# A change to a kernel

A Trainium2 kernel in Tile for eight cores. Each change is traced through the code before it is run; then its result is given, and at the end why.

## The inputs

From the reference program:

~~~python
kernel_name = 'mk_adaln_d1_jaxref_r8_c9245c'
~~~

The reference program's inputs, by name, type and shape, before any split over the cores:

~~~text
L0_attn_x: bfloat16 [4, 256, 256]
L0_attn_Wq: bfloat16 [256, 256]
L0_attn_bq: bfloat16 [256]
L0_attn_Wk: bfloat16 [256, 256]
L0_attn_bk: bfloat16 [256]
L0_attn_Wv: bfloat16 [256, 256]
L0_attn_bv: bfloat16 [256]
L0_attn_Wo: bfloat16 [256, 256]
L0_attn_bo: bfloat16 [256]
L0_ffn_router_weight: bfloat16 [64, 256]
L0_ffn_gate_up_proj: bfloat16 [64, 256, 192]
L0_ffn_down_proj: bfloat16 [64, 96, 256]
L0_c: bfloat16 [4, 256]
L0_wmod: bfloat16 [256, 1536]
~~~

## The kernel

This version passes the check below.

~~~python
import numpy as np
import ml_dtypes
import concourse.bass as bass
import concourse.tile as tile
from concourse import mybir
from concourse.libnrt import PhysicalAddress, get_dma_mask_from_physical, logical_to_physical_core_id
BF = mybir.dt.bfloat16
F32 = mybir.dt.float32
ACT = mybir.ActivationFunctionType
ALU = mybir.AluOpType
AX = mybir.AxisListType
ET = mybir.EngineType
GROUP = [list(range(8))]
def input_shard_spec():
    return {
        "L0_attn_x": (("core_a", "core_b"), None, None),
        "L0_c": (("core_a", "core_b"), None),
    }
def _tables():
    bf = ml_dtypes.bfloat16
    i = np.arange(128)
    ident = np.eye(128)
    tri = np.where(i[None, :] <= i[:, None], 0.0, -1e30)
    ltri = (i[:, None] < i[None, :]).astype(np.float64)
    blk = np.zeros((128, 128))
    blk[i, i // 16] = 1.0
    blk[i, 24 + i // 16] = 1.0
    cst = np.concatenate([tri, tri.T, ltri, -ident, blk, i[:, None] <= i[None, :]], axis=1)
    inv = 1.0 / 10000.0 ** (np.arange(8, dtype=np.float32) / np.float32(8))
    fr = np.arange(256, dtype=np.float32)[:, None] * inv[None, :]
    d = np.arange(128) % 16
    sgn = np.where(np.arange(128) % 2 == 0, -1.0, 1.0)[:, None]
    cos = np.cos(fr)[:, d // 2].T * 0.5
    sin = np.sin(fr)[:, d // 2].T * 0.5 * sgn
    par = (np.arange(128) // 16) % 2
    trig = np.zeros((2, 128, 1024))
    for hf in range(2):
        ca, sa = cos[:, hf * 128:hf * 128 + 128], sin[:, hf * 128:hf * 128 + 128]
        ms = [(par == e)[:, None] for e in range(2)]
        trig[hf] = np.concatenate([ca, cos[:, 0:128], sa, sin[:, 0:128]] + [t_ * m for m in ms for t_ in (ca, sa)], axis=1)
    core = np.zeros((8, 128, 16), np.float32)
    for p in range(8):
        core[p, :, 0] = 0.0 if p % 2 else -1e30
        core[p, :, 1:9] = (np.arange(8) < p)[None, :]
        core[p, :, 9] = p % 2
    return ident.astype(bf), cst.astype(bf), trig.astype(bf), core
def kernel(tc: tile.TileContext, ins: dict, outs: list) -> None:
    nc = tc.nc
    x, c = ins["L0_attn_x"], ins["L0_c"]
    wmod = ins["L0_wmod"]
    out = outs[0]
    id_np, cst_np, trig_np, core_np = _tables()
    id_d = nc.inline_tensor(id_np, name="k_id")
    cst_d = nc.inline_tensor(cst_np, name="k_cst")
    trig_d = nc.inline_tensor(trig_np, name="k_trig")
    core_d = nc.inline_tensor(core_np, name="k_core")
    V, A, P, G, SP = nc.vector, nc.scalar, nc.tensor, nc.gpsimd, nc.sync
    with tc.sbuf_pool(name="sb", bufs=1) as sb, tc.psum_pool(name="ps", bufs=6) as pp, tc.psum_pool(name="p1", bufs=1) as p1, \
            tc.sbuf_pool(name="wk", bufs=3) as wk, \
            tc.manual_schedule(engines={ET.PE, ET.Activation, ET.DVE, ET.Pool, ET.SP}):
        def bank(shape, dt=F32, name="pb"):
            return pp.tile(shape, dt, name=name, tag="bank")
        def S(shape, dt, name):
            return sb.tile(shape, dt, name=name)
        xb = S([128, 2, 256], BF, "xb")
        ident_t = S([128, 128], BF, "ident")
        ident = ident_t[:]
        crow = S([1, 256], BF, "crow")
        wnat = {nm: S([128, 2, 256], BF, "n" + nm) for nm in ("Wq", "Wk", "Wv", "Wo")}
        wm = S([128, 2, 1536], BF, "wm")
        cst = S([128, 6, 128], BF, "cst")
        trig = S([128, 1024], BF, "trig")
        trigk = trig[:, 0:512].rearrange("p (r t) -> p r t", r=2)
        trigq = trig[:, 512:1024].rearrange("p (s r t) -> p s r t", s=2, r=2)
        core = S([128, 16], F32, "core")
        rnat = S([64, 256], BF, "rnat")
        brow = S([2, 256], BF, "brow")
        bro2 = S([2, 256], BF, "bro2")
        brw2 = S([2, 256], BF, "brw2")
        def wsrc(nm):
            return ins["L0_attn_" + nm][:, :].rearrange("(k p) f -> p k f", p=128)
        zt = S([128, 512], BF, "zt")
        V.memset(zt[:], 0.0)
        ones = S([128, 128], BF, "ones")
        V.memset(ones[:], 1.0)
        mhalf = S([128, 1], F32, "mhalf")
        G.memset(mhalf[:], -0.5)
        warm = S([1, 1], F32, "warm")
        A.dma_start(out=crow[:], in_=c[:, :])
        A.dma_start(out=ident, in_=id_d[:, :])
        A.activation(warm[:], zt[0:1, 0:1], ACT.Tanh)
        A.dma_start(out=brow[0:1, :], in_=ins["L0_attn_bk"][:].unsqueeze(0))
        A.dma_start(out=brow[1:2, :], in_=ins["L0_attn_bq"][:].unsqueeze(0))
        SP.dma_start(out=xb[:, 0, :], in_=x[0, 0:128, :])
        SP.dma_start(out=xb[:, 1, :], in_=x[0, 128:256, :])
        SP.dma_start(out=wnat["Wq"][:], in_=wsrc("Wq"))
        SP.dma_start(out=wm[:, :, 0:512], in_=wmod[:, 0:512].rearrange("(k p) f -> p k f", p=128))
        G.dma_start(out=wnat["Wk"][:], in_=wsrc("Wk"))
        G.dma_start(out=bro2[0:1, :], in_=ins["L0_attn_bv"][:].unsqueeze(0))
        vpid = V.partition_id()
        xown = xb[:, bass.ds(vpid % 2, 1), :].squeeze(1)
        pid = SP.partition_id()
        SP.dma_start(out=trig[:], in_=trig_d[bass.ds(pid % 2, 1), :, :].squeeze(0))
        SP.dma_start(out=cst[:], in_=cst_d[:, :].rearrange("p (a b) -> p a b", a=6))
        SP.dma_start(out=wnat["Wv"][:], in_=wsrc("Wv"))
        SP.dma_start(out=core[:], in_=core_d[bass.ds(pid, 1), :, :].squeeze(0))
        SP.dma_start(out=wm[:, :, 512:1536], in_=wmod[:, 512:1536].rearrange("(k p) f -> p k f", p=128))
        SP.dma_start(out=wnat["Wo"][:], in_=wsrc("Wo"))
        SP.dma_start(out=rnat[:], in_=ins["L0_ffn_router_weight"][:, :])
        fy = p1.tile([128, 512], F32, name="fy", tag="y")
        def filler(n, fb=fy):
            for _ in range(n):
                P.matmul(fb[:], zt[:, 0:128], zt[:], start=True, stop=True)
        gu_d = ins["L0_ffn_gate_up_proj"]
        dn_d = ins["L0_ffn_down_proj"]
        NL = 8
        eg = 64 // NL
        gu = [S([128, eg, 2, 2, 96], BF, f"gu{g}") for g in range(NL)]
        dn = S([128, 48, 256], BF, "dn")
        dv = dn_d.rearrange("e i h -> (e i) h").rearrange("(j p) h -> p j h", p=128)
        def load_gu(eng, g):
            eng.dma_start(out=gu[g][:].rearrange("p e k w i -> p e (k w i)"), in_=gu_d[g * eg:(g + 1) * eg, :, :].rearrange("e (p k) f -> p e (k f)", k=2))
        for g in range(NL - 1):
            load_gu(SP, g)
        def load_dn(eng, a, b):
            eng.dma_start(out=dn[:, a:b, :], in_=dv[:, a:b, :])
        load_dn(SP, 0, 12)
        tri, triT, ltri, nident, blk, keep = (cst[:, i, :] for i in range(6))
        xh = S([128, 2, 256], BF, "xh")
        st = S([128, 3, 6], F32, "st")
        mv = S([128, 3, 2], F32, "mv")
        rs = S([128, 3], F32, "rs")
        ve = S([128, 3], F32, "ve")
        def stats(i, src):
            V.bn_stats(st[:, i, :], src)
            V.bn_aggr(mv[:, i, :], st[:, i, :])
            V.tensor_scalar(ve[:, i:i + 1], mv[:, i, 1:2], 1e-5, None, ALU.add)
            G.tensor_tensor(rs[:, i:i + 1], ve[:, i:i + 1], mhalf[:], ALU.pow)
        filler(5)
        stats(1, xb[:, 0, :])
        cps = bank([128, 2], F32, "cps")
        for k in range(2):
            P.matmul(cps[:, k:k + 1], crow[0:1, k * 128:(k + 1) * 128], ones[0:1, 0:1], start=True, stop=True)
        filler(2)
        cth = S([128, 2], F32, "cth")
        A.activation(cth[:], cps[:], ACT.Tanh, scale=0.5)
        cs2 = S([128, 2], F32, "cs2")
        csf = S([128, 2], F32, "csf")
        csb = S([128, 2, 2], BF, "csb")
        stats(0, xown)
        V.scalar_tensor_tensor(cs2[:], cth[:], 1.0, cps[:], ALU.add, ALU.mult)
        V.tensor_scalar(csb[:, :, 0], cs2[:], 0.5, None, ALU.mult)
        G.tensor_scalar(csf[:], cs2[:], 0.5, None, ALU.mult)
        G.tensor_tensor(csb[:, :, 1], csf[:], csb[:, :, 0], ALU.subtract)
        V.tensor_scalar(xh[:, 1, :], xb[:, 0, :], mv[:, 1, 0:1], rs[:, 1:2], ALU.subtract, ALU.mult)
        V.tensor_scalar(xh[:, 0, :], xown, mv[:, 0, 0:1], rs[:, 0:1], ALU.subtract, ALU.mult)
        b2 = brow[:].rearrange("r (a two) -> r a two", two=2)
        s2 = brw2[:].rearrange("r (a two) -> r a two", two=2)
        G.tensor_copy(s2[:, :, 0], b2[:, :, 1])
        G.tensor_copy(s2[:, :, 1], b2[:, :, 0])
        G.dma_start(out=bro2[1:2, :], in_=ins["L0_attn_bo"][:].unsqueeze(0))
        wT = {nm: S([128, 2, 256], BF, "T" + nm) for nm in ("Wk", "Wq")}
        wR = {nm: S([128, 2, 256], BF, "R" + nm) for nm in ("Wk", "Wq")}
        def wtr(nm):
            ps = bank([128, 2, 256], BF, "t" + nm)
            for o in range(2):
                for k in range(2):
                    P.transpose(ps[:, k, o * 128:(o + 1) * 128], wnat[nm][:, o, k * 128:(k + 1) * 128], ident)
            A.copy(wT[nm][:], ps[:])
            pv = ps[:].rearrange("p k (a two) -> p (k a) two", two=2)
            rv = wR[nm][:].rearrange("p k (a two) -> p (k a) two", two=2)
            A.copy(rv[:, :, 0], pv[:, :, 1])
            A.copy(rv[:, :, 1], pv[:, :, 0])
        mps = p1.tile([128, 12], F32, name="mps", tag="o")
        modc = S([128, 12], F32, "modc")
        def mod_mm(j, base, step, parts=1, dst=mps):
            n = 2 * parts
            for i in range(n):
                k, q = divmod(i, parts)
                P.matmul(dst[:, j:j + 1], wm[:, k, base:base + 127 * step + 1:step], csb[:, k, q:q + 1], start=(i == 0), stop=(i == n - 1))
        wtr("Wk")
        wtr("Wq")
        hps = bank([128, 2, 2, 128], BF, "hps")
        hT = S([128, 2, 2, 128], BF, "hT")
        for b in (1, 0):
            for k in range(2):
                P.transpose(hps[:, k, b, :], xh[:, b, k * 128:(k + 1) * 128], ident)
        for j in range(4):
            mod_mm(j, j * 128, 1)
        V.tensor_copy(modc[:, 0:2], mps[:, 0:2])
        V.tensor_scalar(modc[:, 2:4], mps[:, 2:4], 1.0, None, ALU.add)
        for k in range(2):
            V.tensor_scalar(hT[:, k], hps[:, k], modc[:, 2 + k:3 + k], modc[:, k:k + 1], ALU.mult, ALU.add)
        bps = bank([128, 2, 4], BF, "bps")
        for k in range(2):
            P.transpose(bps[:, k, 0:2], brow[:, k * 128:(k + 1) * 128], ident[0:2, 0:2])
            P.transpose(bps[:, k, 2:4], brw2[:, k * 128:(k + 1) * 128], ident[0:2, 0:2])
        bcol = S([128, 2, 4], F32, "bcol")
        V.tensor_copy(bcol[:], bps[:])
        qx = S([128, 2, 2, 128], BF, "qx")
        kT = S([128, 2, 2, 128], BF, "kT")
        def qk_mm(t):
            os = slice(t * 128, t * 128 + 128)
            kps = bank([128, 2, 256], F32, f"kps{t}")
            qps = bank([128, 2, 128], F32, f"qps{t}")
            for k in range(2):
                for r, w_ in enumerate((wT, wR)):
                    P.matmul(kps[:, r, :], w_["Wk"][:, k, os], hT[:, k].rearrange("p b t -> p (b t)"), start=(k == 0 and r == 0), stop=(k == 1), skip_group_check=True)
            for r, w_ in enumerate((wT, wR)):
                for k in range(2):
                    P.matmul(qps[:, r, :], w_["Wq"][:, k, os], hT[:, k, 0, :], start=(k == 0), stop=(k == 1))
            return kps, qps
        def qk_rope(t, kps, qps):
            qb = wk.tile([128, 2, 128], BF, name=f"qb{t}", tag="qb")
            kt = wk.tile([128, 2, 256], BF, name=f"kt{t}", tag="kt")
            if t == 0:
                for r in range(2):
                    V.scalar_tensor_tensor(kt[:, r, :], kps[:, r, :], bcol[:, t, 2 * r:2 * r + 1], trigk[:, r, :], ALU.add, ALU.mult)
            else:
                kb = wk.tile([128, 2, 256], BF, name=f"kb{t}", tag="kb")
                for r in range(2):
                    A.activation(kb[:, r, :], kps[:, r, :], ACT.Identity, bias=bcol[:, t, 2 * r:2 * r + 1])
                V.tensor_tensor(kt[:], kb[:], trigk, ALU.mult)
            for r in range(2):
                A.activation(qb[:, r, :], qps[:, r, :], ACT.Identity, bias=bcol[:, t, 2 * r + 1:2 * r + 2])
            V.tensor_tensor(kT[:, t].rearrange("p b t -> p (b t)"), kt[:, 0, :], kt[:, 1, :], ALU.add)
            qt = wk.tile([128, 2, 2, 128], BF, name=f"qt{t}", tag="qt")
            V.tensor_tensor(qt[:], qb[:].unsqueeze(1).broadcast_to([128, 2, 2, 128]), trigq, ALU.mult)
            V.tensor_tensor(qx[:, t], qt[:, :, 0, :], qt[:, :, 1, :], ALU.add)
        kq0 = qk_mm(0)
        kq1 = qk_mm(1)
        qk_rope(0, *kq0)
        qk_rope(1, *kq1)
        psv = bank([128, 2, 256], BF, "wtv")
        for o in range(2):
            for k in range(2):
                P.transpose(psv[:, k, o * 128:(o + 1) * 128], wnat["Wv"][:, o, k * 128:(k + 1) * 128], ident)
        wvT = S([128, 2, 256], BF, "wvT")
        A.copy(wvT[:], psv[:])
        filler(5)
        woS = S([128, 2, 256], BF, "woS")
        dgs = S([128, 4, 128], BF, "dgs")
        vx = S([128, 2, 16, 17], BF, "vx")
        G.memset(vx[:, 0, :, 16:17], 1.0)
        G.tensor_copy(vx[:, 1, :, 16], core[:, 9:10].broadcast_to([128, 16]))
        def v_mm(b):
            for k in range(2):
                P.matmul(vps[:, b, :], hT[:, k, b, :], wvT[:, k, :], start=(k == 0), stop=(k == 1))
        m4 = S([128, 2, 2, 2, 2, 2], F32, "m4")
        def pass1(t, pr):
            sps = [bank([128, 2, 2, 128], F32, f"sp{t}{pr}{r}") for r in range(2)]
            for s in range(2):
                for r in range(2):
                    rg = 2 * pr + r
                    rows = slice(32 * rg, 32 * rg + 32)
                    P.matmul(sps[r][:, s].rearrange("p b t -> p (b t)"), qx[rows, t, s, :], kT[rows, t].rearrange("p b t -> p (b t)"), start=(s == 0), stop=False, tile_position=(32 * rg, 0), skip_group_check=True)
            for r in range(2):
                P.matmul(sps[r][:, :, 0, :], ident, tri.unsqueeze(1).broadcast_to([128, 2, 128]), start=False, stop=True, skip_group_check=True)
            for r in range(2):
                V.tensor_reduce(m4[:, t, pr, r], sps[r][:], AX.X, ALU.max)
        mpad = [S([128, 128], BF, f"mpad{t}") for t in range(2)]
        mT = [S([128, 128], BF, f"mT{t}") for t in range(2)]
        for t in range(2):
            G.memset(mpad[t][:], 0.0)
        def mmax(t):
            mv_ = m4[:, t].rearrange("p a r s b -> p (a r) s b")
            mp4 = mpad[t][:].rearrange("p (r j) -> p r j", r=4)
            V.scalar_tensor_tensor(mp4[:, :, 0:2], mv_[:, :, :, 1], core[:, 0:1], mv_[:, :, :, 0], ALU.add, ALU.max)
            V.tensor_scalar(mp4[:, :, 2:4], mp4[:, :, 0:2], core[:, 0:1], None, ALU.subtract)
        def mtr(t):
            mtp = bank([128, 128], BF, f"mtp{t}")
            P.transpose(mtp[:], mpad[t][:], ident)
            V.tensor_copy(mT[t][:], mtp[:])
        pT = S([128, 2, 4, 2, 2, 128], BF, "pT")
        def pass2(t, pr):
            sps = [bank([128, 2, 2, 128], F32, f"st{t}{pr}{r}") for r in range(2)]
            for b in range(2):
                for s in range(2):
                    for r in range(2):
                        rg = 2 * pr + r
                        rows = slice(32 * rg, 32 * rg + 32)
                        P.matmul(sps[r][:, b, s, :], kT[rows, t, b, :], qx[rows, t, s, :], start=(b == 0 and s == 0), stop=False, tile_position=(32 * rg, 0), skip_group_check=True)
            for b in range(2):
                for s in range(2):
                    for r in range(2):
                        rg = 2 * pr + r
                        rows = slice(32 * rg, 32 * rg + 32)
                        col = 32 * rg + 2 * b + s
                        P.matmul(sps[r][:, b, s, :], nident[rows, col:col + 1].broadcast_to([32, 128]), mT[t][rows, :], start=False, stop=False, tile_position=(32 * rg, 0), skip_group_check=True)
            for r in range(2):
                rg = 2 * pr + r
                P.matmul(sps[r][:, 0], ident, triT.unsqueeze(1).broadcast_to([128, 2, 128]), start=False, stop=True, skip_group_check=True)
                A.activation(pT[:, t, rg].rearrange("p b s q -> p (b s q)"), sps[r][:].rearrange("p b s q -> p (b s q)"), ACT.Exp)
        def direct(t, pr, masked):
            sps = [bank([128, 2, 2, 128], F32, f"sd{t}{pr}{r}") for r in range(2)]
            for b in range(2):
                for s in range(2):
                    for r in range(2):
                        rg = 2 * pr + r
                        rows = slice(32 * rg, 32 * rg + 32)
                        P.matmul(sps[r][:, b, s, :], kT[rows, t, b, :], qx[rows, t, s, :], start=(b == 0 and s == 0), stop=not masked, tile_position=(32 * rg, 0), skip_group_check=True)
            for r in range(2):
                rg = 2 * pr + r
                if masked:
                    P.matmul(sps[r][:, 0], ident, triT.unsqueeze(1).broadcast_to([128, 2, 128]), start=False, stop=True, skip_group_check=True)
                A.activation(pT[:, t, rg].rearrange("p b s q -> p (b s q)"), sps[r][:].rearrange("p b s q -> p (b s q)"), ACT.Exp)
        def mask(t, pr):
            pv = pT[:, t, 2 * pr:2 * pr + 2, 0]
            V.tensor_tensor(pv, pv, keep.unsqueeze(1).unsqueeze(1).broadcast_to([128, 2, 2, 128]), ALU.mult)
        sq = S([128, 2, 4, 128], BF, "sq")
        mx2 = S([16, 2], F32, "mx2")
        okt = S([16, 1], BF, "okt")
        oki = S([1, 1], mybir.dt.int32, "oki")
        ops_ = []
        rec = S([128, 16], F32, "rec")
        ob = S([128, 16, 16], BF, "ob")
        oT = S([128, 2, 128], BF, "oT")
        def av_mm(t):
            ops_.append(p1.tile([128, 8, 17], F32, name="ops0", tag="o") if t == 0 else bank([128, 8, 17], F32, "ops1"))
            for rg in range(4):
                for s in range(2):
                    h = t * 8 + rg * 2 + s
                    for b in range(2):
                        P.matmul(ops_[t][:, h - 8 * t, :], pT[:, t, rg, b, s, :], vx[:, b, h, :], start=(b == 0), stop=(b == 1))
        def av_rec(t):
            hs = slice(8 * t, 8 * t + 8)
            V.reciprocal(rec[:, hs], ops_[t][:, :, 16])
        def av_norm(t):
            hs = slice(8 * t, 8 * t + 8)
            V.tensor_tensor(ob[:, hs, :], ops_[t][:, :, 0:16], rec[:, hs].unsqueeze(2).broadcast_to([128, 8, 16]), ALU.mult)
        def av_flip(t):
            otp = bank([128, 128], BF, f"otp{t}")
            P.transpose(otp[:], ob[:, 8 * t:8 * t + 8, :].rearrange("p h d -> p (h d)"), ident)
            V.tensor_copy(oT[:, t, :], otp[:])
        for t, eng in ((0, G), (1, V)):
            eng.tensor_tensor(sq[:, t, 2:4, :], kT[:, t], kT[:, t], ALU.mult)
            eng.tensor_tensor(sq[:, t, 0:2, :], qx[:, t], qx[:, t], ALU.mult)
        direct(0, 0, False)
        direct(0, 1, False)
        for j in range(4):
            mod_mm(4 + j, (512 if j < 2 else 1280) + (j % 2) * 128, 1, parts=2)
        filler(1)
        sg4 = S([128, 4], F32, "sg4")
        ab4 = S([128, 4], F32, "ab4")
        gcol = S([128, 4], F32, "gcol")
        V.tensor_scalar(sg4[:], mps[:, 4:8], 0.0, -0.5, ALU.is_ge, ALU.add)
        V.scalar_tensor_tensor(ab4[:], sg4[:], 4.0, mps[:, 4:8], ALU.mult, ALU.mult)
        V.scalar_tensor_tensor(gcol[:], ab4[:], 0.5, sg4[:], ALU.max, ALU.mult)
        nb = bank([16, 3, 128], F32, "nb")
        for t in range(2):
            for i in range(2):
                P.matmul(nb[:, 0, :], blk[:, 16 * t:16 * t + 16], sq[:, t, i, :], start=(t == 0 and i == 0), stop=(t == 1), skip_group_check=True)
            P.matmul(nb[:, 1:3, :], blk[:, 16 * t:16 * t + 16], sq[:, t, 2:4, :], start=False, stop=(t == 1), skip_group_check=True)
        V.tensor_reduce(mx2[:, 0:1], nb[:, 0, :], AX.X, ALU.max)
        V.tensor_reduce(mx2[:, 1:2], nb[:, 1:3, :], AX.XY, ALU.max)
        V.tensor_scalar(okt[:], mx2[:, 0:1], mx2[:, 1:2], 6400.0, ALU.mult, ALU.is_le)
        mask(0, 0)
        direct(1, 0, False)
        vps = bank([128, 2, 256], F32, "vps")
        v_mm(0)
        v_mm(1)
        mask(0, 1)
        direct(1, 1, True)
        okp = bank([1, 2], F32, "okp")
        P.matmul(okp[:, 0:1], ones[0:16, 0:1], okt[:], start=True, stop=True)
        V.tensor_copy(vx[:, 0, :, 0:16], vps[:, 0].rearrange("p (h d) -> p h d", h=16))
        V.tensor_copy(oki[:], okp[:, 0:1])
        V.tensor_scalar(vx[:, 1, :, 0:16], vps[:, 1].rearrange("p (h d) -> p h d", h=16), core[:, 9:10], None, ALU.mult)
        mask(1, 0)
        for o in range(2):
            G.tensor_scalar(woS[:, o, :], wnat["Wo"][:, o, :], gcol[:, o:o + 1], None, ALU.mult)
        wops = bank([128, 2, 256], BF, "wops")
        for o in range(2):
            for k in range(2):
                P.transpose(wops[:, k, o * 128:(o + 1) * 128], woS[:, o, k * 128:(k + 1) * 128], ident)
        bps2 = bank([128, 2, 2], BF, "bps2")
        for k in range(2):
            P.transpose(bps2[:, k, :], bro2[:, k * 128:(k + 1) * 128], ident[0:2, 0:2])
        woT = S([128, 2, 256], BF, "woT")
        A.copy(woT[:], wops[:])
        bcb = S([128, 2, 2], BF, "bcb")
        A.copy(bcb[:], bps2[:])
        for o in range(4):
            G.tensor_scalar(dgs[:, o, :], ident, gcol[:, o:o + 1], None, ALU.mult)
        identf = S([128, 128], F32, "identf")
        G.tensor_copy(identf[:], ident)
        corb = S([1, 8], BF, "corb")
        G.tensor_copy(corb[:], core[0:1, 1:9])
        fin = S([128, 8, 256], BF, "fin")
        engs = (ET.PE, ET.Activation, ET.DVE)
        nok = nc.values_load(oki[0:1, 0:1], engines=engs)
        with tc.If(nok != 16, preferred_fallthrough_block=False):
            for t in range(2):
                for pr in range(2):
                    pass1(t, pr)
                mmax(t)
                mtr(t)
                for pr in range(2):
                    pass2(t, pr)
        aps = p1.tile([128, 256], F32, name="aps", tag="y")
        av_mm(0)
        av_rec(0)
        av_norm(0)
        av_mm(1)
        av_rec(1)
        av_norm(1)
        for k in range(2):
            P.matmul(aps[:], bcb[:, k, 0:1].broadcast_to([128, 128]), woT[:, k, :], start=(k == 0), stop=False, skip_group_check=True)
        for o in range(2):
            P.matmul(aps[:, o * 128:(o + 1) * 128], bcb[:, o, 1:2].broadcast_to([128, 128]), dgs[:, o, :], start=False, stop=False, skip_group_check=True)
        av_flip(0)
        rps = bank([128, 2, 64], BF, "rps")
        for k in range(2):
            P.transpose(rps[:, k, :], rnat[:, k:k + 255:2], ident[0:64, 0:64])
        av_flip(1)
        gbp = bank([128, 256], F32, "gbp")
        for o in range(2):
            P.matmul(gbp[:, o * 128:(o + 1) * 128], ones[:], dgs[:, 2 + o, :], start=True, stop=True)
        P.matmul(aps[:], oT[:, 0, :], woT[:, 0, :], start=False, stop=False, skip_group_check=True)
        P.matmul(aps[:], oT[:, 1, :], woT[:, 1, :], start=False, stop=True, skip_group_check=True)
        G.memset(fin[:], 0.0)
        A.activation(warm[:], zt[0:1, 0:1], ACT.Silu)
        x1 = S([128, 256], F32, "x1")
        V.tensor_tensor(x1[:], aps[:], xown, ALU.add)
        fb = bank([128, 512], F32, "fill")
        filler(5, fb)
        mps2 = bank([128, 4], F32, "mps2")
        for j in range(4):
            mod_mm(j, (768 if j < 2 else 1024) + (j % 2), 2, dst=mps2)
        rwT = S([128, 2, 64], F32, "rwT")
        gb = S([128, 256], F32, "gb")
        A.copy(modc[:, 8:10], mps2[:, 0:2])
        A.activation(modc[:, 10:12], mps2[:, 2:4], ACT.Copy, bias=1.0)
        A.copy(rwT[:], rps[:])
        A.copy(gb[:], gbp[:])
        filler(2, fb)
        stats(2, x1[:])
        xc = S([128, 256], F32, "xc")
        V.tensor_scalar(xc[:], x1[:], mv[:, 2, 0:1], None, ALU.subtract)
        dr = S([128, 128], F32, "dr")
        V.tensor_scalar(dr[:], identf[:], rs[:, 2:3], None, ALU.mult)
        h2ps = [bank([128, 128], F32, f"h2ps{k}") for k in range(2)]
        h2b = S([128, 2, 128], BF, "h2b")
        h2f = S([128, 2, 128], F32, "h2f")
        for k in range(2):
            P.matmul(h2ps[k][:], xc[:, k:k + 255:2], dr[:], start=True, stop=True)
        for k in range(2):
            V.tensor_scalar(h2b[:, k, :], h2ps[k][:], modc[:, 10 + k:11 + k], modc[:, 8 + k:9 + k], ALU.mult, ALU.add)
        for k in (1, 0):
            A.activation(h2f[:, k, :], h2ps[k][:], ACT.Identity, scale=modc[:, 10 + k:11 + k], bias=modc[:, 8 + k:9 + k])
        hU = S([128, 64, 96], BF, "hU")
        hW = S([128, 64, 96], BF, "hW")
        hWT = S([128, 48, 128], BF, "hWT")
        wtb = S([128, 64], BF, "wtb")
        yps = None
        def gate_up(g):
            gp = bank([128, 4, 96], F32, f"gp{g}")
            up = bank([128, 4, 96], F32, f"up{g}")
            gt, el = divmod(4 * g, eg)
            for k in range(2):
                for w, dst in enumerate((gp, up)):
                    P.matmul(dst[:], h2b[:, k, :], gu[gt][:, el:el + 4, k, w, :], start=(k == 0), stop=(k == 1))
            sg = wk.tile([128, 4, 96], BF, name=f"sg{g}", tag="sg")
            A.activation(sg[:], gp[:], ACT.Silu)
            V.tensor_tensor(hU[:, 4 * g:4 * g + 4, :], sg[:], up[:], ALU.mult)
        def weigh(g):
            es = slice(4 * g, 4 * g + 4)
            V.tensor_tensor(hW[:, es, :], hU[:, es, :], wtb[:, es].unsqueeze(2).broadcast_to([128, 4, 96]), ALU.mult)
        def flip(g):
            pt = bank([128, 3, 128], BF, f"pt{g}")
            flat = hW[:, 4 * g:4 * g + 4, :].rearrange("p e i -> p (e i)")
            for j in range(3):
                P.transpose(pt[:, j, :], flat[:, j * 128:(j + 1) * 128], ident)
            A.copy(hWT[:, 3 * g:3 * g + 3, :], pt[:])
        def down(g):
            for j in range(3 * g, 3 * g + 3):
                P.matmul(yps[:], hWT[:, j, :], dn[:, j, :], start=(j == 0), stop=(j == 47))
        lg = S([128, 64], F32, "lg")
        m8 = S([128, 8], F32, "m8")
        lg2 = S([128, 64], F32, "lg2")
        msk = S([128, 64], BF, "msk")
        nmx = S([128, 1], F32, "nmx")
        cnt = S([1, 64], BF, "cnt")
        call = S([1, 8, 64], BF, "call")
        th = S([128, 64], F32, "th")
        om = S([128, 64], F32, "om")
        em = S([128, 64], F32, "em")
        den = S([128, 1], F32, "den")
        gate_up(0)
        gate_up(1)
        lps = p1.tile([128, 64], F32, name="lps", tag="o")
        for k in range(2):
            P.matmul(lps[:], h2f[:, k, :], rwT[:, k, :], start=(k == 0), stop=(k == 1))
        V.tensor_copy(lg[:], lps[:])
        V.max(m8[:], lg[:])
        gate_up(2)
        V.match_replace(lg2[:], m8[:], lg[:], -3e38)
        V.tensor_scalar(nmx[:], m8[:, 0:1], -0.5, None, ALU.mult)
        V.tensor_tensor(msk[:], lg2[:], lg[:], ALU.is_lt)
        gate_up(3)
        A.activation(th[:], lg[:], ACT.Tanh, bias=nmx[:], scale=0.5)
        gate_up(4)
        cps2 = p1.tile([1, 64], F32, name="cps2", tag="o")
        P.matmul(cps2[:], ones[:, 0:1], msk[:], start=True, stop=True)
        V.tensor_copy(cnt[:], cps2[:])
        with tc.collective(replica_groups=GROUP, shared_outs=[call[:]], sems=1) as cc:
            (recv,) = cc.sems
            inc = cc.remote_dma_broadcast_einops(call[:], cnt[:], remote_sem=recv, repeat="R p f -> S p R f")
            load_gu(G, NL - 1)
            for a in (12, 24, 36):
                load_dn(G, a, a + 12)
            cc.wait_inc(recv, inc, acquire=[call[:]])
        V.tensor_scalar(om[:], th[:], -1.0, 1.0, ALU.mult, ALU.add)
        gate_up(5)
        V.reciprocal(om[:], om[:])
        gate_up(6)
        V.scalar_tensor_tensor(em[:], th[:], 1.0, om[:], ALU.add, ALU.mult)
        gate_up(7)
        V.scalar_tensor_tensor(em[:], em[:], 1.0, msk[:], ALU.mult, ALU.mult, accum_out=den[:])
        gate_up(8)
        V.reciprocal(den[:], den[:])
        gate_up(9)
        V.tensor_scalar(em[:], em[:], den[:], None, ALU.mult)
        gate_up(10)
        pps = p1.tile([128, 64], F32, name="pps", tag="o")
        P.matmul(pps[:], ltri, msk[:], start=True, stop=False)
        for r in range(8):
            P.matmul(pps[:], corb[0:1, r:r + 1].broadcast_to([1, 128]), call[0:1, r, :], start=False, stop=(r == 7))
        V.scalar_tensor_tensor(wtb[:], pps[:], 127.5, em[:], ALU.is_lt, ALU.mult)
        yps = p1.tile([128, 256], F32, name="yps", tag="y")
        weigh(0)
        gate_up(11)
        for g in range(12, 16):
            weigh(g - 11)
            gate_up(g)
            flip(g - 12)
            if g > 12:
                down(g - 13)
        for g in range(4, 16):
            if g + 1 < 16:
                weigh(g + 1)
            flip(g)
            down(g - 1)
        down(15)
        yg = S([128, 256], F32, "yg")
        V.tensor_tensor(yg[:], yps[:], gb[:], ALU.mult)
        x2 = S([128, 256], BF, "x2")
        V.tensor_tensor(x2[:], yg[:], x1[:], ALU.add)
        with tc.collective(replica_groups=GROUP, shared_outs=[fin[:]], sems=1) as cc:
            (recv,) = cc.sems
            for arm in tc.SwitchCoreId([ET.Pool]):
                rank = arm.logical % 8
                node4 = arm.node_id_4
                root = logical_to_physical_core_id(arm.logical - rank, node4, trn_type="TRN2")
                pa = PhysicalAddress.from_phys(root)
                mask = get_dma_mask_from_physical(arm.pa.phys, root)
                cc.remote_dma(fin[:, rank, :], x2[:], remote_sem=recv, pid=pa.pnc, routing_id=pa.rid, dma_engine_mask=mask)
                if rank == 0:
                    total = 0
                    for r in range(8):
                        src = logical_to_physical_core_id(arm.logical + r, node4, trn_type="TRN2")
                        total += bin(get_dma_mask_from_physical(src, root)).count("1")
                    cc.wait_inc(recv, total, acquire=[fin[:]])
        ov = out.rearrange("b (s t) f -> t (b s) f", s=2)
        SP.dma_start(out=ov[:, 0:4, :], in_=fin[:, 0:4, :])
        A.dma_start(out=ov[:, 4:8, :], in_=fin[:, 4:8, :])
~~~

## The check

Each version is built for the chip and then run in the instruction-level simulator with its race detector on. The run must end, and the outputs must be finite and agree with the reference within bounds. A version can fail by a data race, a semaphore race, a deadlock, NaN or inf, wrong values, a read of memory that it has not written, or a refusal by the build. The simulator fills memory that was never written with NaN and refuses most reads of bytes that still belong to an earlier tile. Tile gives a tile its slot at its first write; tiles of one tag take their slots in the order in which the code first writes them, while other ready work may be reordered; a deadlock over slots is found when the kernel is built.

## Change 1, to the kernel above

~~~diff
--- before.py
+++ after.py
@@ -365,7 +365,8 @@
         P.matmul(okp[:, 0:1], ones[0:16, 0:1], okt[:], start=True, stop=True)
         V.tensor_copy(vx[:, 0, :, 0:16], vps[:, 0].rearrange("p (h d) -> p h d", h=16))
         V.tensor_copy(oki[:], okp[:, 0:1])
-        V.tensor_scalar(vx[:, 1, :, 0:16], vps[:, 1].rearrange("p (h d) -> p h d", h=16), core[:, 9:10], None, ALU.mult)
+        xo = S([128, 256], BF, "xo")
+        V.tensor_copy(xo[:], xown)
         mask(1, 0)
         for o in range(2):
             G.tensor_scalar(woS[:, o, :], wnat["Wo"][:, o, :], gcol[:, o:o + 1], None, ALU.mult)
@@ -397,7 +398,9 @@
                 mtr(t)
                 for pr in range(2):
                     pass2(t, pr)
+        V.tensor_scalar(vx[:, 1, :, 0:16], vps[:, 1].rearrange("p (h d) -> p h d", h=16), core[:, 9:10], None, ALU.mult)
         aps = p1.tile([128, 256], F32, name="aps", tag="y")
+        P.matmul(aps[:], ident, xo[:], start=True, stop=False, skip_group_check=True)
         av_mm(0)
         av_rec(0)
         av_norm(0)
@@ -405,7 +408,7 @@
         av_rec(1)
         av_norm(1)
         for k in range(2):
-            P.matmul(aps[:], bcb[:, k, 0:1].broadcast_to([128, 128]), woT[:, k, :], start=(k == 0), stop=False, skip_group_check=True)
+            P.matmul(aps[:], bcb[:, k, 0:1].broadcast_to([128, 128]), woT[:, k, :], start=False, stop=False, skip_group_check=True)
         for o in range(2):
             P.matmul(aps[:, o * 128:(o + 1) * 128], bcb[:, o, 1:2].broadcast_to([128, 128]), dgs[:, o, :], start=False, stop=False, skip_group_check=True)
         av_flip(0)
@@ -421,7 +424,7 @@
         G.memset(fin[:], 0.0)
         A.activation(warm[:], zt[0:1, 0:1], ACT.Silu)
         x1 = S([128, 256], F32, "x1")
-        V.tensor_tensor(x1[:], aps[:], xown, ALU.add)
+        A.copy(x1[:], aps[:])
         fb = bank([128, 512], F32, "fill")
         filler(5, fb)
         mps2 = bank([128, 4], F32, "mps2")
@@ -434,9 +437,9 @@
         A.copy(rwT[:], rps[:])
         A.copy(gb[:], gbp[:])
         filler(2, fb)
-        stats(2, x1[:])
+        stats(2, aps[:])
         xc = S([128, 256], F32, "xc")
-        V.tensor_scalar(xc[:], x1[:], mv[:, 2, 0:1], None, ALU.subtract)
+        V.tensor_scalar(xc[:], aps[:], mv[:, 2, 0:1], None, ALU.subtract)
         dr = S([128, 128], F32, "dr")
         V.tensor_scalar(dr[:], identf[:], rs[:, 2:3], None, ALU.mult)
         h2ps = [bank([128, 128], F32, f"h2ps{k}") for k in range(2)]
@@ -452,7 +455,7 @@
         hW = S([128, 64, 96], BF, "hW")
         hWT = S([128, 48, 128], BF, "hWT")
         wtb = S([128, 64], BF, "wtb")
-        yps = None
+        yps = ypb = None
         def gate_up(g):
             gp = bank([128, 4, 96], F32, f"gp{g}")
             up = bank([128, 4, 96], F32, f"up{g}")
@@ -474,7 +477,10 @@
             A.copy(hWT[:, 3 * g:3 * g + 3, :], pt[:])
         def down(g):
             for j in range(3 * g, 3 * g + 3):
-                P.matmul(yps[:], hWT[:, j, :], dn[:, j, :], start=(j == 0), stop=(j == 47))
+                if g < 3:
+                    P.matmul(ypb[:], hWT[:, j, :], dns[:, j, :], start=(j == 0), stop=(j == 8))
+                else:
+                    P.matmul(yps[:], hWT[:, j, :], dn[:, j, :], start=(j == 9), stop=(j == 47))
         lg = S([128, 64], F32, "lg")
         m8 = S([128, 8], F32, "m8")
         lg2 = S([128, 64], F32, "lg2")
@@ -510,6 +516,9 @@
             for a in (12, 24, 36):
                 load_dn(G, a, a + 12)
             cc.wait_inc(recv, inc, acquire=[call[:]])
+        dns = S([128, 9, 256], BF, "dns")
+        for j in range(9):
+            G.tensor_tensor(dns[:, j, :], dn[:, j, :], gb[:], ALU.mult)
         V.tensor_scalar(om[:], th[:], -1.0, 1.0, ALU.mult, ALU.add)
         gate_up(5)
         V.reciprocal(om[:], om[:])
@@ -528,24 +537,29 @@
             P.matmul(pps[:], corb[0:1, r:r + 1].broadcast_to([1, 128]), call[0:1, r, :], start=False, stop=(r == 7))
         V.scalar_tensor_tensor(wtb[:], pps[:], 127.5, em[:], ALU.is_lt, ALU.mult)
         yps = p1.tile([128, 256], F32, name="yps", tag="y")
+        ypb = p1.tile([128, 256], F32, name="ypb", tag="o")
         weigh(0)
+        weigh(1)
         gate_up(11)
         for g in range(12, 16):
-            weigh(g - 11)
+            weigh(g - 10)
             gate_up(g)
             flip(g - 12)
-            if g > 12:
-                down(g - 13)
         for g in range(4, 16):
-            if g + 1 < 16:
-                weigh(g + 1)
+            if g + 2 < 16:
+                weigh(g + 2)
             flip(g)
-            down(g - 1)
+            if g > 4:
+                down(g - 2)
+        down(14)
         down(15)
-        yg = S([128, 256], F32, "yg")
-        V.tensor_tensor(yg[:], yps[:], gb[:], ALU.mult)
+        for g in range(3):
+            down(g)
+        z = S([128, 256], F32, "z")
+        V.tensor_tensor(z[:], yps[:], gb[:], ALU.mult)
+        V.tensor_tensor(z[:], z[:], x1[:], ALU.add)
         x2 = S([128, 256], BF, "x2")
-        V.tensor_tensor(x2[:], yg[:], x1[:], ALU.add)
+        V.tensor_tensor(x2[:], ypb[:], z[:], ALU.add)
         with tc.collective(replica_groups=GROUP, shared_outs=[fin[:]], sems=1) as cc:
             (recv,) = cc.sems
             for arm in tc.SwitchCoreId([ET.Pool]):
~~~

### Trace

1. The diff in order.
 - The `vx[:, 1, :, 0:16]` scaling by `core[:, 9:10]` leaves its place. A new SBUF tile `xo` [128,256] BF is filled from `xown` there.
 - After the `If`, the scaling reappears, and a matmul of `ident` and `xo` opens `aps` (tag "y").
 - The first `bcb` matmul loses its `start`.
 - `x1` becomes an ACT copy of `aps`. `stats(2, ...)` and `xc` read `aps` directly.
 - `down` is split: j 0..8 go to `ypb` with `dns`, j 9..47 to `yps` with `dn`.
 - `dns` [128,9,256] is built on Pool after the counts collective.
 - `ypb` takes tag "o". `weigh` runs two ahead, `down` is reordered, and `z` replaces `yg`.

2. `vps` now lives across the `If`. Does that starve tag "bank", with `bufs=6`? At the `If`, the other bank tiles have their last readers in earlier code: `nb` by the reductions, `okp` by `oki`, `wops` and `bps2` by ACT copies, the `sd1..` pairs by the Exp calls. So `vps` holds one slot and five serve the body.
 - `pass1` takes two tiles and frees them by `tensor_reduce`. `mtr` takes one, freed by the copy into `mT`. `pass2` takes two, freed by Exp.
 - At most two are needed at once for progress, and no body instruction depends on the late `vps` reader.
 - One point needs care. After `vps` come `sd110`, `sd111`, `okp`, `wops`, `bps2`, so the first tile of the body is the sixth after it. A strict ring would give it `vps`'s own slot and block. Tile allocates slots from a free pool at first write, so any freed slot serves, and this reading gives no cycle.

3. Is `vx[:,1]` complete before its use? Columns 0..15 are written by `V.tensor_scalar(vx[:, 1, :, 0:16], vps[:, 1]...)` after the `If` and before `av_mm(0)` in code. Column 16 is still written by the Pool copy. The read-after-write is tracked, and DVE depends on nothing later on PE. The operand is one PSUM input plus a pointer scalar, which is legal. Closed.

4. Does the residual enter `aps` correctly? `xown` and `xo` are both bf16, so the copy is exact. `ident.T @ xo` equals `xo`, with a [128,256] output of 1024 B in one bank.
 - `start=True` now sits on this matmul and sets the written bits on all four quadrants and columns 0..255. Both `bcb` matmuls, the two `dgs` halves and the two `oT` matmuls then add with `start=False`. The Trainium skill's page "PSUM — Partial Sum Buffer" says an opening flag clears bits over its own bank and written quadrants.
 - Between them run `av_mm` openings in `ops0` (tag "o") and `ops1` (tag "bank"), the `otp`, `rps` transposes and `gbp`. All are other banks, so none clears the bits of `aps`.
 - `fy`, the previous tile of tag "y", is last written by `filler(1)`; the later fillers use `fb`. `xo` is written unconditionally before the `If`.

5. `A.copy(x1[:], aps[:])` on ACT and `bn_stats` plus `xc` on DVE read one bank. Can they collide? The PSUM page counts read against read as a collision. Tile serialises any same-bank pair of two engines within a tensor, which orders `bn_stats` and `xc` against the copy. The shape already occurs at `h2ps[k]`, read by DVE for `h2b` and by ACT for `h2f` with no data dependence, so the same tracker is what orders it there. Values: `x1` is the same fp32 sum up to addition order. VectorE may read PSUM in fp32, one PSUM input each.

6. Tag "y" next: `yps` is first written by `down(3)`, after `x1`, `stats(2)` and `xc`. Nothing reads `aps` later, because `z` uses `x1`. Closed.

7. `dns`: `dn[:, 0:12]` arrives by `load_dn(SP, 0, 12)`, so j = 0..8 is covered. The three Pool loads write j 12 onward, disjoint. `gb` is written by an ACT copy earlier in code.
 - Pool reads only SBUF, and a bf16 by fp32 input mix occurs already in `G.tensor_tensor(csb[:, :, 1], csf[:], csb[:, :, 0], ...)`.
 - The nine operations follow the collective block on Pool, and no peer's broadcast depends on them: the broadcast is issued before. They precede the second collective without a cycle.
 - Is scaling valid? `gbp` is `ones.T @ diag`, so every row holds the same gate per column f. Scaling column f of `dn` equals scaling the output column. One extra bf16 rounding on 9 of 48 blocks is small.

8. Loops by hand. `weigh(0)`, `weigh(1)`; g=12: `weigh(2)`, `flip(0)`; g=15: `weigh(5)`, `flip(3)`. Second loop g=4: `weigh(6)`, `flip(4)`, no `down`; g=5: `flip(5)`, `down(3)`; g=13: `weigh(15)`, `down(11)`; g=15: `flip(15)`, `down(13)`. Then `down(14)`, `down(15)`, `down(0..2)`.
 - Each `weigh` precedes its `flip`, each `flip` its `down`, every index once. `gate_up(15)` precedes `weigh(15)`.
 - `hWT` has 48 blocks, none overwritten. `yps` starts at j=9, the first issued, and stops at 47. `ypb` runs 0 to 8, start and stop matched. Both names are closure variables assigned before the first call.

9. `ypb` in tag "o": order is mps, ops0, lps, cps2, pps, ypb. `pps` is last read for `wtb`, on which every `weigh` depends, so its slot is free before `down(0)`. PSUM stays at 6 + 1 + 1 = 8 banks.

10. The tail: `z = yps*gb`, then `z + x1`, then `ypb + z` into bf16 `x2`. At most one PSUM input each, and the in-place add has equal addresses. While DVE reads `yps`, PE writes `ypb` in another bank. All contributions appear once: the scaled blocks are not multiplied by `gb` again.

11. Space: `dns` 4608 B and `xo` 512 B; `z` replaces `yg` at equal size. The growth is 5120 B. The large tiles (`gu` 49152, `dn` 24576, `hU`, `hW`, `hWT` 36864) with the rest come to roughly 175 KiB, well below the roughly 208 KiB usable.

12. Weighing: no certain fault was met. The riskiest access is the late read of `vps` across the `If`, closed by free-pool slots with five left for a body needing two; a ring would turn it into a deadlock at the build. Second is the ACT and DVE reading of `aps`, closed by bank serialisation. The forecast is that the version passes.

Verdict before the run: it passes the check (chance of passing: 82 in 100).

### Result

The version deadlocked.

~~~text
concourse.bass_interp.DeadlockException: Deadlock detected!
Tile sp000_460 (needed by I-459, BassTileConditionalBlock from kernel.py::393) is waiting for a slot of tag 'bank' of pool 'ps' (bufs=6); only 1 of that tag's slots is held (by vps_404), but this control-flow block can't start until as many are free as its body uses.
If the tiles on a line above must be live at the same time, raise bufs= for their tag or give some of them another tag.
Core 0, ins I-598, InstTensorScalarPtr from kernel.py::401 deadlocked waiting for instruction I-459, BassTileConditionalBlock from kernel.py::393 to start in instruction I-598
Core 0, ins I-600, InstMatmult from kernel.py::403 deadlocked waiting for instruction I-459, BassTileConditionalBlock from kernel.py::393 to start in instruction I-600
Core 0, ins I-602, InstMatmult from kernel.py::324 deadlocked waiting for instruction I-504, InstActivation from kernel.py::293 to complete in instruction I-602
Core 0, ins I-602, InstMatmult from kernel.py::324 deadlocked waiting for instruction I-600, InstMatmult from kernel.py::403 to start in instruction I-602
Core 0, ins I-603, InstMatmult from kernel.py::324 deadlocked waiting for instruction I-598, InstTensorScalarPtr from kernel.py::401 to complete in instruction I-603
Core 0, ins I-603, InstMatmult from kernel.py::324 deadlocked waiting for instruction I-504, InstActivation from kernel.py::293 to complete in instruction I-603
Core 0, ins I-603, InstMatmult from kernel.py::324 deadlocked waiting for instruction I-602, InstMatmult from kernel.py::324 to start in instruction I-603
Core 0, ins I-604, InstMatmult from kernel.py::324 deadlocked waiting for instruction I-603, InstMatmult from kernel.py::324 to start in instruction I-604
Core 0, ins I-605, InstMatmult from kernel.py::324 deadlocked waiting for instruction I-598,
~~~

## Trying a fix

The message, cut at its end, says the conditional block I-459 needs a slot of tag 'bank' while one slot is held by vps_404. A control-flow block is scheduled as one unit and starts only when all the slots its body uses are free or already held by tiles that the body uses. The body makes 2 x (2+2+1+2+2) = 18 bank tiles against bufs=6, so it likely uses all six. Change 1 moved the last reader of `vps`, the scaling into `vx[:, 1, :, 0:16]` (I-598, line 401), behind the `If`. The block waits for the release of `vps`, and I-598 waits for the block to start. The repair must read `vps` for the last time before the `If`. PSUM is full at 6+1+1 banks, so a further slot is unavailable. Every other bank tile written before the block has its last reader before it.

~~~diff
--- before.py
+++ after.py
@@ -369,4 +369,5 @@
         V.tensor_copy(xo[:], xown)
         mask(1, 0)
+        V.tensor_scalar(vx[:, 1, :, 0:16], vps[:, 1].rearrange("p (h d) -> p h d", h=16), core[:, 9:10], None, ALU.mult)
         for o in range(2):
             G.tensor_scalar(woS[:, o, :], wnat["Wo"][:, o, :], gcol[:, o:o + 1], None, ALU.mult)
@@ -399,5 +400,4 @@
                 for pr in range(2):
                     pass2(t, pr)
-        V.tensor_scalar(vx[:, 1, :, 0:16], vps[:, 1].rearrange("p (h d) -> p h d", h=16), core[:, 9:10], None, ALU.mult)
         aps = p1.tile([128, 256], F32, name="aps", tag="y")
         P.matmul(aps[:], ident, xo[:], start=True, stop=False, skip_group_check=True)
~~~

With the scaling placed after `mask(1, 0)`, `vps` is released before the block and all six bank slots can come free. The scaling waits only for `v_mm(1)` and `core`, both earlier, so no new cycle arises; tile counts and space stay as they were. What the deadlock hid is the rest of change 1: the two engines reading `aps`, the Pool products into `dns`, and the split `down`. Each was recounted without a fault, which leaves a small risk. Chance of passing: 88 in 100.

The patched version passed the check.

The run confirms that moving the scaling, the last read of `vps`, ahead of the block cures the fault for the check; the patched version was not run on a chip. Both hunks are one move. The patch gives up the placing of the scaling behind the `If`. Copying `vps[:, 1]` to SBUF before the block would likely keep that place, but no run tested it. Still, "must read `vps` for the last time before the `If`" was too strong. The message also offers another tag: tag "o" has no live tile between the last read of `mps`, for `ab4`, and the first write of `ops0`, so `vps` could likely take its slot and be read behind the block. No run tested that either.

## Why change 1 failed

The rule comes from the message: a control-flow block whose body does not use the held tiles starts only when as many slots of a tag are free as its body uses. A bank tile that is written before the `If`, not used in its body and last read after it is held all that time, so a body that needs all six slots cannot start. The message counts one slot as held and still finds too few free, so this body uses all six. The kernel before the change had the same `If` and was protected by the scaling standing before it.

On a chip. The build stops while the instructions are being ordered, so no program exists and nothing reaches a chip.

The trace in hindsight. Step 2 visited the right place and closed it wrongly. It said "At most two are needed at once for progress" and "no body instruction depends on the late `vps` reader", treating body tiles as taken one by one from a free pool. The unchecked assumption was that slots inside the `If` are granted as they are in straight code, while Tile schedules an `If` as one discrete unit. Step 12 repeated the fault with "five left for a body needing two". The exact demand rule is only in the message, but the held tile and the body's many tiles of that tag were printed.

Step 12 also framed the risk as ring against free pool, which is not what decided it. Its second risk, the ACT and DVE reading of `aps`, did not fail in the patched version.

Step 11's "roughly 175 KiB" is unsupported: its listed tiles come to 110592 B, and the remainder was never added. The printed shapes sum to about 184 KiB before any padding, so the figure was also too low, though still under the limit.

To carry over. When a pool tile is written before a control-flow block such as `tc.If` and last read after it, add the slots of its tag held in this way to the slots of that tag that the body uses. If the sum is greater than `bufs`, the body does not use the held tile, and `tc.manual_schedule` keeps the tile's last reader behind the block, the block cannot start.
